# Row attention with residual, then a top-2 mixture-of-experts feed-forward

A Trainium2 kernel in raw Bass, and a series of changes to it. Each change is traced through the code, then its result is given.

The kernel handles 2304 tokens in 8 chunks of 288, software-pipelined over steps -3 to 8: each compute engine runs its own `step`, in which chunks n - 1 to n + 3 stand at different stages. PE writes projections, scores, attention output and expert counts into eight PSUM banks; ACT and DVE read them for channel norm, softmax, residual, token norm and top-2 gating. Pool scatters each chunk's rows, with id and gate, into the expert-sorted `slots`, from two `rows` buffers that `s_free` hands back. After the chunks, 52 tiles of 128 slots pass through the expert layers, and the two results per token are added to the residual. All order between engines comes from hand-placed semaphore waits on running counts.

## The inputs

The reference program's inputs, by name, type and shape:

~~~text
x: float32 [4, 128, 24, 24]
L0_conv_w_qkv: float32 [384, 128]
L0_conv_w_out: float32 [128, 128]
L0_conv_b_out: float32 [128]
L0_ffn_W_gate: float32 [128, 16]
L0_ffn_W1: float32 [16, 128, 256]
L0_ffn_W2: float32 [16, 256, 128]
~~~

## The kernel

This version passes the check below. Parts that the changes do not touch are left out, as marked.

~~~python
from contextlib import ExitStack
import numpy as np
import concourse.bass as bass
from concourse import mybir
F32 = mybir.dt.float32
BF16 = mybir.dt.bfloat16
I32 = mybir.dt.int32
U32 = mybir.dt.uint32
ALU = mybir.AluOpType
ACT = mybir.ActivationFunctionType
AX = mybir.AxisListType
P = 128
B, C, H, W = 4, 128, 24, 24
HEADS = 8
HD = C // HEADS
SCALE = HD ** -0.5
E = 16
HID = 256
NHALF = HID // P
EPS_C = 1e-6
EPS_T = 1e-5
TOK = B * H * W
RG = 4
WP = 32
GT = RG * W
NG = 3
CT = NG * GT
CR = NG * RG
NCH = TOK // CT
HF = 2
HQ = HEADS // HF
NP = HEADS // 2
TOPK = 2
TS = 128
CAP = TOK + TS
RW = C + 4
ID, GATE = C, C + 1
NT = (TOPK * TOK + E * (TS - 1)) // TS + 1
XB = 8
WB = 4
HEAD = NT % XB
LOOPS = NT // XB - 1
YROWS = TOPK * TOK
WARM = 10
KEEP = 3
IN_RANGE = "clamped where the tile table is worked out"
SKIP = 8192
def build(nc, x, w_qkv, w_out, b_out, w_gate, w1, w2, out):
    x_v = x.rearrange("b c h w -> c b (h w)")
    out_v = out.rearrange("b c h w -> c b (h w)")
    slots = nc.dram_tensor("slots", (E * CAP, RW), F32, kind="Internal").ap()
    y_rows = nc.dram_tensor("y_rows", (YROWS, C), F32, kind="Internal").ap()
    ctx = ExitStack()
    with ctx:
        def sb(name, shape, dt=F32):
            return ctx.enter_context(nc.sbuf_tensor(name, shape, dt))
        def sem(name):
            return ctx.enter_context(nc.semaphore(name))
# ... lines 59 to 153 left out
        NY = TOK // P
        FB = 4
        YB = [(m, min(m + FB, NY)) for m in range(0, NY, FB)]
# ... lines 157 to 159 left out
        ps = ctx.enter_context(nc.psum_tensor("ps", [P, 8 * 512], F32))
        def bank(i, n=512, p=P):
            return ps[0:p, i * 512:i * 512 + n]
        XC_Q, VAR_K, S0, AV0, V_B, PJ_B, TR_B, POS_B = 0, 1, 2, 4, 4, 5, 6, 7
        TL = ps[0:GT, TR_B * 512:TR_B * 512 + NG * (C + E)]
        POS = ps[0:GT, POS_B * 512:POS_B * 512 + NG * E]
        CNT = ps[0:P, POS_B * 512 + 64:POS_B * 512 + 64 + E]
        TAB = ps[0:P, POS_B * 512 + 128:POS_B * 512 + 128 + 3 * NT]
# ... lines 168 to 239 left out
        NCST = 12
        CREDIT = 1
        TPI = 2
        def has(k):
            return not isinstance(k, int) or 0 <= k < NCH
        def steps(eng, step):
            for n in range(-3, 1):
                step(n, n % 2)
            with eng.Fori(0, (NCH - 4) // 2) as i:
                for j in (1, 2):
                    step(i * 2 + j, j % 2)
            for n in range(NCH - 3, NCH + 1):
                step(n, n % 2)
        def tiles(eng, step, last=NT):
            for j in range(HEAD):
                step(0, j)
            with eng.Fori(0, LOOPS) as i:
                for j in range(HEAD, HEAD + XB):
                    step(i, j)
            for t in range(HEAD + LOOPS * XB, last):
                step(0, t)
        def used(i, j):
            return i * 16 + 16 * (j // XB + 1)
        block = ctx.enter_context(nc.Block())
        @block.sync
        def _(sp):
            sp.dma_start(wqkv_sb[:, :, :], w_qkv.rearrange("(a o) c -> o a c", a=3)).then_inc(s_win, 16)
            sp.dma_start(x_sb[:, 0:TOK // B], x_v[:, 0, :]).then_inc(s_xin[0], 16)
            sp.dma_start(x_sb[:, TOK // B:].rearrange("c (b n) -> c b n", b=B - 1),
                         x_v[:, 1:, :]).then_inc(s_xin[1], 16)
            sp.wait_ge(s_cstv, 2)
            sp.dma_start(slots.rearrange("(e p) w -> p e w", e=E)[0:TS, :, :],
                         pad_rows[:, :].unsqueeze(1).broadcast_to([P, E, RW])).then_inc(s_pre, 16)
            sp.wait_ge(s_xin[1], 16)
            sp.dma_start(w_sb[:, :, 0:HID], w1.rearrange("e d h -> d e h")).then_inc(s_wl, 16)
            for f in range(NHALF):
                sp.dma_start(w_sb[:, :, HID + f * C:HID + (f + 1) * C],
                             w2[:, f * P:(f + 1) * P, :].rearrange("e p d -> p e d")).then_inc(s_wl, 16)
            sp.sem_inc(s_free, TPI)
            with sp.Fori(0, NCH // TPI) as i:
                for c in range(TPI):
                    sp.wait_ge(s_scat[c], i * (16 * TOPK * NG) + 16 * TOPK * NG)
                    sp.sem_inc(s_free, 1)
            sp.wait_ge(s_tab, 1)
            sp.wait_ge(s_pre, 16)
            sp.wait_ge(s_scat[0], 16 * TOPK * NG * NCH // 2)
            sp.wait_ge(s_scat[1], 16 * TOPK * NG * NCH // 2)
            def load(off, i, j):
                sp.dma_start(xs[j % XB][:, :], slots[bass.DynSlice(off, TS), :]).then_inc(s_ld[j % XB], 16)
            def offsets(t, n):
                return nc.values_load_multi_w_load_instructions(
                    rowoff[0:1, bass.ds(t, n)], engines=(sp.engine,), min_val=0, max_val=E * CAP - TS,
                    skip_runtime_bounds_check_because=IN_RANGE)[1]
            for j0 in range(0, XB, 4):
                for j, off in enumerate(offsets(j0, 4)):
                    load(off, 0, j0 + j)
            def reload(i, j, off):
                t = i * XB + j
                sp.wait_ge(s_trx, t + 1)
                sp.wait_ge(s_ret, t + 1)
                load(off, i, j)
            for j, off in enumerate(offsets(XB, HEAD)):
                reload(0, j, off)
            with sp.Fori(0, LOOPS) as i:
                for j, off in enumerate(offsets(i * XB + HEAD + XB, XB)):
                    reload(i, HEAD + j, off)
            for b in range(XB):
                sp.wait_ge(s_ysc[b], 16 * len(range(b, NT, XB)))
            y_v = y_rows.rearrange("(k n p) d -> p k n d", k=TOPK, p=P)
            for b, (n0, n1) in enumerate(YB):
                for k in range(TOPK):
                    sp.dma_start(yk[:, k, n0 * C:n1 * C].rearrange("p (n d) -> p n d", d=C),
                                 y_v[:, k, n0:n1, :]).then_inc(s_yk[b], 16)
            for b in range(B):
                sp.wait_ge(s_fin, -(-(b + 1) * (TOK // B) // (FB * P)))
                sp.dma_start(out_v[:, b, :], fin[:, b * (TOK // B):(b + 1) * (TOK // B)]).then_inc(s_out, 16)
            sp.wait_ge(s_out, 16 * B)
        @block.gpsimd
        def _(pool):
            g = nc.gpsimd
            for free in (s_ids, s_tcp):
                pool.sem_inc(free, CREDIT)
            g.memset(chunk_step[:, :, :], float(CT))
            g.memset(ident[:, :], 0.0).then_inc(s_cst, 1)
            g.memset(tri[:, :], 0.0).then_inc(s_cst, 1)
            g.memset(hmask[:, :], 1.0).then_inc(s_cst, 1)
            pool.wait_ge(s_cst, 3)
            g.affine_select(out=ident[:, :], in_=ident[:, :], compare_op=ALU.not_equal, fill=1.0,
                            base=0, pattern=[[-1, P]], channel_multiplier=1).then_inc(s_cst, 1)
            g.affine_select(out=tri[:, :], in_=tri[:, :], compare_op=ALU.is_ge, fill=1.0,
                            base=0, pattern=[[-1, GT]], channel_multiplier=1).then_inc(s_cst, 1)
            g.affine_select(out=hmask[:, :], in_=hmask[:, :], compare_op=ALU.is_ge, fill=0.0,
                            base=0, pattern=[[-HD, HEADS]], channel_multiplier=1).then_inc(s_cst, 1)
            pool.wait_ge(s_cst, 6)
            g.affine_select(out=hmask[:, :], in_=hmask[:, :], compare_op=ALU.is_ge, fill=0.0,
                            base=HD - 1, pattern=[[HD, HEADS]], channel_multiplier=-1).then_inc(s_cst, 1)
            exact = dict(allow_small_or_imprecise_dtypes=True)
            g.iota(iota_e[:, :], pattern=[[1, E]], base=0, channel_multiplier=0, **exact).then_inc(s_cst, 1)
            g.iota(ebase[:, :], pattern=[[CAP, E]], base=0, channel_multiplier=0, **exact).then_inc(s_cst, 1)
            g.iota(ids[:, :, :], pattern=[[TOK, TOPK], [GT, NG]], base=0, channel_multiplier=1,
                   **exact).then_inc(s_cst, 1)
            g.iota(iota_s[:, :], pattern=[[0, 1]], base=0, channel_multiplier=TS, **exact).then_inc(s_cst, 1)
            g.iota(iota_p[:, :], pattern=[[0, 1]], base=0, channel_multiplier=1, **exact).then_inc(s_cst, 1)
            pool.wait_ge(s_pre, 16)
            def step(n, c):
                if has(n):
                    pool.wait_ge(s_t, n + 1)
                    pool.sem_inc(s_carrier, 1)
                    g.tensor_copy(t_sb[:, bass.ds(n * CT, CT)], tc[c][:, :]).then_inc(s_tcp, 1)
                m, o = n - 1, 1 - c
                if has(m):
                    pool.wait_ge(s_rows, m + 1)
                    pool.sem_inc(s_carrier, 1)
                    g.tensor_copy(rows[o][:, 1, :, 0:C], rows[o][:, 0, :, 0:C]).then_inc(s_rows2, 1)
                    pool.wait_ge(s_rows2, m + 1)
                    pool.wait_ge(s_meta, m + 1)
                    pool.sem_inc(s_carrier, 1)
                    for k in range(TOPK):
                        for gr in range(NG):
                            g.indirect_dma_start(
                                out=slots[:, :],
                                out_offset=bass.IndirectOffsetOnAxis(
                                    ap=dest[o][:, k * NG + gr:k * NG + gr + 1], axis=0),
                                in_=rows[o][:, k, gr, :], in_offset=None).then_inc(s_scat[o], 16)
                    g.tensor_tensor(ids[:, :, :], ids[:, :, :], chunk_step[:, :, :], ALU.add).then_inc(s_ids, 1)
            steps(pool, step)
            def scatter_outputs(i, j):
                b = j % XB
                pool.wait_ge(s_y, i * XB + j + 1)
                pool.sem_inc(s_carrier, 1)
                g.indirect_dma_start(
                    out=y_rows[:, :], out_offset=bass.IndirectOffsetOnAxis(ap=ret[b][:, 0:1], axis=0),
                    in_=y_sb[b][:, :], in_offset=None,
                    bounds_check=YROWS - 1, oob_is_err=False).then_inc(s_ysc[b], 16)
            tiles(pool, scatter_outputs)
        @block.scalar
        def _(act):
            a = nc.scalar
            act.dma_start(wout_sb[:, :], w_out).then_inc(s_win, 16)
            act.dma_start(wg[:, :], w_gate).then_inc(s_win, 16)
            act.dma_start(bo[:, :], b_out.rearrange("(c a) -> c a", a=1)).then_inc(s_win, 16)
            act.preload_act_table_set("natural_log_exp_and_others")
            act.wait_ge(s_cst, NCST)
            act.wait_ge(s_wtp, 1)
            a.activation(wT[:, :, :], bank(1).rearrange("p (a c) -> p a c", a=4), ACT.Copy).then_inc(s_wt, 1)
            act.wait_ge(s_wtp, 2)
            a.activation(wgc[:, :], bank(0, E), ACT.Copy).then_inc(s_wt, 1)
            def squares(k, c):
                act.wait_ge(s_xc, k + 1)
                a.activation(sq[c][:, :], bank(XC_Q, CT), ACT.Square).then_inc(s_sq, 1)
            def channel_rstd(k):
                act.wait_ge(s_var, k + 1)
                if not isinstance(k, int) or k > 0:
                    act.wait_ge(s_xn, k)
                a.activation(lnv[:, :], bank(VAR_K, CT), ACT.Ln, bias=eps_c[:, 0:1]).then_inc(s_lnv, 1)
                act.wait_ge(s_lnv, k + 1)
                a.activation(rstd[:, :], lnv[:, :], ACT.Exp, scale=-0.5).then_inc(s_rs, 1)
            def queries(k, c):
                act.wait_ge(s_qp, k + 1)
                a.activation(qs[c][:, :].rearrange("p (a w) -> p a w", w=WP)[:, :, 0:W],
                             bank(XC_Q, CT).rearrange("p (a w) -> p a w", w=W), ACT.Copy).then_inc(s_q, 1)
            def masked_keys(k, c):
                act.wait_ge(s_kp, k + 1)
                for hq in range(HQ):
                    last = a.activation(km[c][:, hq, :], bank(VAR_K, CT), ACT.Identity,
                                        bias=zero_c[:, 0:1], scale=kmask[:, hq:hq + 1])
                last.then_inc(s_km, 1)
            def values(k, c):
                act.wait_ge(s_vp, k + 1)
                a.activation(vs[c][:, :], bank(V_B, NG * C), ACT.Copy).then_inc(s_vs, 1)
            def exps(k, c):
                act.wait_ge(s_sub, k + 1)
                a.activation(ex[c][:, :, 0:W], es[c][:, :, :], ACT.Exp).then_inc(s_e, 1)
            def first_heads(n, c):
                act.wait_ge(s_av, n + 1)
                a.activation(av0[:, :].rearrange("p (r n) -> p r n", r=RG), av_view[:, :, 0, :], ACT.Identity,
                             bias=zero_c[:, 0:1], scale=pmask[:, 0:1]).then_inc(s_av0, 1)
            def token_rows(n):
                act.wait_ge(s_lg, n + 1)
                if not isinstance(n, int) or n > 0:
                    act.wait_ge(s_rows, n)
                a.activation(tl_sb[:, :], TL, ACT.Copy).then_inc(s_tl, 1)
            def token_rstd(m):
                act.wait_ge(s_bmv, m + 1)
                a.activation(lnv2[:, :], bmv[:, :, 1], ACT.Ln, bias=eps_t[0:GT, 0:1]).then_inc(s_lnv2, 1)
                act.wait_ge(s_lnv2, m + 1)
                a.activation(rstd2[:, :], lnv2[:, :], ACT.Exp, scale=-0.5).then_inc(s_rs2, 1)
            def normed_rows(m, c):
                act.wait_ge(s_st, m + 1)
                act.wait_ge(s_free, m + 1)
                for gr in range(NG):
                    last = a.activation(rows[c][:, 0, gr, 0:C], tl_sb[:, gr * (C + E):gr * (C + E) + C],
                                        ACT.Identity, bias=nmr[:, gr:gr + 1], scale=rstd2[:, gr:gr + 1])
                last.then_inc(s_rows, 1)
            def gate_exps(m):
                act.wait_ge(s_m0, m + 1)
                for gr in range(NG):
                    a.activation(junk[:, gr, :], lg[:, gr, :], ACT.Exp, bias=nm0[:, gr:gr + 1],
                                 accum_out=esum[:, gr:gr + 1])
                a.activation(e2[:, :], dm[:, :], ACT.Exp).then_inc(s_gx, 1)
            def step(n, c):
                o = 1 - c
                if has(n + 3):
                    squares(n + 3, o)
                if has(n + 3):
                    channel_rstd(n + 3)
                if has(n - 1):
                    token_rstd(n - 1)
                if has(n + 1):
                    exps(n + 1, o)
                if has(n):
                    first_heads(n, c)
                if has(n + 3):
                    queries(n + 3, o)
                if has(n - 1):
                    normed_rows(n - 1, o)
                if has(n + 3):
                    masked_keys(n + 3, o)
                if has(n + 2):
                    values(n + 2, c)
                if has(n):
                    token_rows(n)
                if has(n - 1):
                    gate_exps(n - 1)
            act.wait_ge(s_cstv, 2)
            steps(act, step)
            def take_xT(i, j):
                act.wait_ge(s_trx, i * XB + j + 1)
                a.activation(xT[j % 2][:, :], bank(j % 2, TS), ACT.Copy).then_inc(s_xT, 1)
            def gelu(i, j):
                act.wait_ge(s_h, i * XB + j + 1)
                a.activation(hT[j % 2][:, :, :].rearrange("p f s -> p (f s)"), bank(2 + j % 2, HID),
                             ACT.Gelu).then_inc(s_g, 1)
            def tile(i, j):
                last = isinstance(i, int)
                if not last or j + 2 < NT:
                    take_xT(i, j + 2)
                if not last or j + 1 < NT:
                    gelu(i, j + 1)
# ... lines 479 to 483 left out
        def _(dve):
# ... lines 485 to 499 left out
            v.tensor_reduce(pmask[:, :], hmask[:, :].rearrange("c (p a) -> c a p", a=2), AX.X,
                            ALU.add).then_inc(s_masks, 1)
            dve.wait_ge(s_masks, 3)
            v.tensor_tensor(kmask[:, :], hscale[:, 0, :], hscale[:, 1, :], ALU.add)
            v.tensor_scalar(cmat[:, :], ident[:, :], -1.0 / C, None, ALU.add).then_inc(s_cstv, 1)
            v.memset(ones[:, :], 1.0)
            v.memset(one_e[:, :], 1.0)
# ... lines 507 to 514 left out
            dve.wait_ge(s_cst, NCST)
            def layer_norm(k, c):
                dve.wait_ge(s_rs, k + 1)
                v.tensor_tensor(xn[c][:, :].rearrange("p (a w) -> p a w", w=WP)[:, :, 0:W],
                                bank(XC_Q, CT).rearrange("p (a w) -> p a w", w=W),
                                rstd[:, :].rearrange("p (a w) -> p a w", w=W), ALU.mult).then_inc(s_xn, 1)
            NS = HF * NG * HQ
            def row_max(k, c):
                dve.wait_ge(s_s, k + 1)
                v.tensor_reduce(mx[:, :].rearrange("p (f a) -> p f a", f=HF), s_view, AX.X,
                                ALU.max).then_inc(s_mx, 1)
                dve.wait_ge(s_mx, k + 1)
                v.tensor_tensor(es[c][:, :, :].rearrange("p (f a) j -> p f a j", f=HF), s_view,
                                mx[:, :].rearrange("p (f a) -> p f a", f=HF).unsqueeze(3)
                                .broadcast_to([P, HF, NG * HQ, W]), ALU.subtract).then_inc(s_sub, 1)
            def row_sum(k, c):
                dve.wait_ge(s_e, k + 1)
                v.tensor_reduce(den[:, :], ex[c][:, :, 0:W], AX.X, ALU.add).then_inc(s_den, 1)
                dve.wait_ge(s_den, k + 1)
                v.reciprocal(rden[:, :], den[:, :]).then_inc(s_rden, 1)
            def normalise(k, c):
                dve.wait_ge(s_rden, k + 1)
                v.tensor_tensor(ex[c][:, :, 0:W], ex[c][:, :, 0:W],
                                rden[:, :].unsqueeze(2).broadcast_to([P, NS, W]), ALU.mult).then_inc(s_nrm, 1)
            def turn(k, c):
                dve.wait_ge(s_nrm, k + 1)
                v.transpose(exT[c][:, :, :].rearrange("p a w -> p (a w)"),
                            ex[c][:, :, :].rearrange("p a w -> p (a w)")).then_inc(s_et, 1)
            def attn_out(n, c):
                dve.wait_ge(s_av0, n + 1)
                v.scalar_tensor_tensor(o_sb[c][:, :].rearrange("p (r n) -> p r n", r=RG), av_view[:, :, 1, :],
                                       pmask[:, 1:2], av0[:, :].rearrange("p (r n) -> p r n", r=RG),
                                       ALU.mult, ALU.add).then_inc(s_o, 1)
            def residual(n, c):
                dve.wait_ge(s_pj, n + 1)
                if not isinstance(n, int) or n >= 2:
                    dve.wait_ge(s_tcp, n - 1 + CREDIT)
                v.scalar_tensor_tensor(tc[c][:, :], bank(PJ_B, CT), bo[:, 0:1], x_sb[:, bass.ds(n * CT, CT)],
                                       ALU.add, ALU.add).then_inc(s_t, 1)
            def token_stats(m):
                dve.wait_ge(s_tl, m + 1)
                for gr in range(NG):
                    last = v.bn_stats(bst[:, gr, :], tl_sb[:, gr * (C + E):gr * (C + E) + C])
                last.then_inc(s_bst, 1)
                dve.wait_ge(s_win, 64)
                dve.wait_ge(s_bst, m + 1)
                for gr in range(NG):
                    last = v.bn_aggr(bmv[:, gr, :], bst[:, gr, :])
                last.then_inc(s_bmv, 1)
            def mean_term(m):
                dve.wait_ge(s_bmv, m + 1)
                dve.wait_ge(s_rs2, m + 1)
                v.scalar_tensor_tensor(nmr[:, :], bmv[:, :, 0], -1.0, rstd2[:, :], ALU.mult,
                                       ALU.mult).then_inc(s_st, 1)
            def logits(m):
                v.tensor_tensor(lg[:, :, :], tl_sb[:, :].rearrange("p (g e) -> p g e", g=NG)[:, :, C:],
                                rstd2[:, :].unsqueeze(2).broadcast_to([GT, NG, E]), ALU.mult).then_inc(s_lgs, 1)
            def top2(m):
                dve.wait_ge(s_win, 64)
                dve.wait_ge(s_lgs, m + 1)
                for gr in range(NG):
                    last = v.max(m8[:, gr, :], lg[:, gr, :])
                last.then_inc(s_m8, 1)
                dve.wait_ge(s_win, 64)
                dve.wait_ge(s_m8, m + 1)
                for gr in range(NG):
# ... lines 581 to 586 left out
                dve.wait_ge(s_idx, m + 1)
                v.tensor_tensor(oh[:, :, :].rearrange("p k (g e) -> p (k g) e", e=E),
                                iota_e[0:GT, :].unsqueeze(1).broadcast_to([GT, TOPK * NG, E]),
                                idx[:, :, :].rearrange("p k g -> p (k g)").unsqueeze(2)
                                .broadcast_to([GT, TOPK * NG, E]), ALU.is_equal).then_inc(s_oh, 1)
                dve.wait_ge(s_oh, m + 1)
                v.tensor_tensor(mt[:, :, :].rearrange("p g e -> p (g e)"), oh[:, 0, :], oh[:, 1, :],
                                ALU.add).then_inc(s_mt, 1)
            def slot_rows(m, c):
                dve.wait_ge(s_mt, m + 1)
                v.tensor_reduce(msum[:, :], mt[:, :, :].rearrange("p g e -> p e g"), AX.X,
                                ALU.add).then_inc(s_ms, 1)
                dve.wait_ge(s_pos, m + 1)
                v.tensor_tensor(posb[:, :].rearrange("p (g e) -> p g e", g=NG),
                                POS.rearrange("p (g e) -> p g e", g=NG),
                                ebase[0:GT, :].unsqueeze(1).broadcast_to([GT, NG, E]), ALU.add).then_inc(s_pb, 1)
                dve.wait_ge(s_ms, m + 1)
                v.tensor_tensor(macc[:, :], macc[:, :], msum[:, :], ALU.add).then_inc(s_ma, 1)
                dve.wait_ge(s_pb, m + 1 + CREDIT)
                v.tensor_tensor(prod[:, :, :], oh[:, :, :], posb[:, :].unsqueeze(1)
                                .broadcast_to([GT, TOPK, NG * E]), ALU.mult).then_inc(s_pr, 1)
                dve.wait_ge(s_ma, m + 1)
                v.tensor_copy(maccb[:, :], macc[:, :]).then_inc(s_macc, 1)
                dve.wait_ge(s_pr, m + 1)
                v.tensor_reduce(destf[:, :], prod[:, :, :].rearrange("p k (g e) -> p (k g) e", e=E), AX.X,
                                ALU.add).then_inc(s_df, 1)
                dve.wait_ge(s_gx, m + 1)
                v.reciprocal(rg[:, :], esum[:, :]).then_inc(s_rg, 1)
                dve.wait_ge(s_free, m + 1)
                dve.wait_ge(s_df, m + 1)
                v.tensor_copy(dest[c][:, :], destf[:, :])
                dve.wait_ge(s_ids, m + CREDIT)
                v.tensor_copy(rows[c][:, :, :, ID].bitcast(U32), ids[:, :, :])
                dve.wait_ge(s_rg, m + 1)
                v.tensor_copy(rows[c][:, 0, :, GATE], rg[:, :])
                v.tensor_tensor(rows[c][:, 1, :, GATE], rg[:, :], e2[:, :], ALU.mult).then_inc(s_meta, 1)
            def step(n, c):
                o = 1 - c
                if has(n - 1):
                    token_stats(n - 1)
                if has(n + 1):
                    row_max(n + 1, o)
                if has(n + 3):
                    layer_norm(n + 3, o)
                if has(n - 1):
                    mean_term(n - 1)
                if has(n - 1):
                    logits(n - 1)
                if has(n + 1):
                    row_sum(n + 1, o)
                if has(n):
                    attn_out(n, c)
                if has(n + 1):
                    normalise(n + 1, o)
                if has(n):
                    residual(n, c)
                if has(n - 1):
                    top2(n - 1)
                if has(n + 1):
                    turn(n + 1, o)
                if has(n - 1):
                    slot_rows(n - 1, o)
            dve.wait_ge(s_win, 64)
            steps(dve, step)
            step_no = [0]
            def then(*steps_of_one_level):
                for ins in steps_of_one_level:
                    ins.then_inc(s_v, 1)
                    step_no[0] += 1
                dve.wait_ge(s_v, step_no[0])
            dve.wait_ge(s_cnt, 1)
            then(v.tensor_copy(cnt[:, :], CNT),
                 v.tensor_scalar(nt_i[:, :], CNT, float(TS - 1), None, ALU.add))
# ... lines 660 to 677 left out
            v.tensor_scalar(vals[:, 2:3], list_row[:, :], start[:, 0:1], none[:, 0:1], ALU.subtract,
                            ALU.add).then_inc(s_facts, 1)
            dve.wait_ge(s_tabp, 1)
            v.tensor_copy(offs_i[:, :, :].rearrange("p a t -> p (a t)"), TAB[:, 0:2 * NT]).then_inc(s_tab, 1)
# ... lines 682 to 684 left out
            def ahead(off, i, j):
                b = j % XB
                dve.wait_ge(s_ld[b], used(i, j))
                if j >= XB:
                    dve.wait_ge(s_ysc[b], used(i, j - XB))
                elif not isinstance(i, int):
                    dve.wait_ge(s_ysc[b], i * 16)
                v.tensor_copy(gate[b][:, :], xs[b][:, GATE:GATE + 1])
                v.tensor_tensor(ret[b][:, :], xs[b][:, ID:ID + 1].bitcast(U32), skip[:, bass.ds(i * XB + j, 1)],
                                ALU.add).then_inc(s_ret, 1)
                v.tensor_copy(we[j % WB][:, :], w_flat[:, bass.ds(off, HID + NHALF * C)]).then_inc(s_we, 1)
            def expert_offsets(t, n):
                return nc.values_load_multi_w_load_instructions(
                    woff[0:1, bass.ds(t, n)], engines=(dve.engine,), min_val=0,
                    max_val=(E - 1) * (HID + NHALF * C), skip_runtime_bounds_check_because=IN_RANGE)[1]
            def gated(i, j):
                dve.wait_ge(s_yp, i * XB + j + 1)
                v.tensor_scalar(y_sb[j % XB][:, :], bank(6 + j % 2, C), gate[j % XB][:, :], None,
                                ALU.mult).then_inc(s_y, 1)
            def run(i, j0, offs):
                for j, off in enumerate(offs):
                    gated(i, j0 + j - 1)
                    ahead(off, i, j0 + j + 2)
# ... lines 708 to 718 left out
            def both(b, n0, n1):
                dve.wait_ge(s_yk[b], 16 * TOPK)
                v.tensor_tensor(ysum[:, n0 * C:n1 * C], yk[:, 0, n0 * C:n1 * C], yk[:, 1, n0 * C:n1 * C],
                                ALU.add).then_inc(s_ys, 1)
            def last_sum(b, n0, n1):
                dve.wait_ge(s_yt, b + 1)
                v.tensor_tensor(fin[:, n0 * P:n1 * P], ps[:, n0 * P:n1 * P], t_sb[:, n0 * P:n1 * P],
                                ALU.add).then_inc(s_fin, 1)
            both(0, *YB[0])
            for b in range(len(YB)):
                if b + 1 < len(YB):
                    both(b + 1, *YB[b + 1])
                last_sum(b, *YB[b])
        @block.tensor
        def _(pe):
            mm = nc.tensor.matmul
            pe.wait_ge(s_cstv, 1)
            for _ in range(WARM):
                mm(bank(7), zeros[:, 0:P], zeros[:, :], start=True, stop=True)
            pe.wait_ge(s_cst, NCST)
            pe.wait_ge(s_win, 64)
            for k in range(3):
                nc.tensor.transpose(ps[:, 512 + k * C:512 + (k + 1) * C], wqkv_sb[:, k, :], ident[:, :])
            nc.tensor.transpose(ps[:, 512 + 3 * C:512 + 4 * C], wout_sb[:, :], ident[:, :]).then_inc(s_wtp, 1)
            pe.wait_ge(s_cstv, 2)
            mm(bank(0, E), cmat[:, :], wg[:, :], start=True, stop=True).then_inc(s_wtp, 1)
            pe.wait_ge(s_wt, 2)
            pe.wait_ge(s_xin[0], 16)
            def centre(k):
                if isinstance(k, int) and k == 2:
                    pe.wait_ge(s_xin[1], 16)
                if not isinstance(k, int) or k > 0:
                    pe.wait_ge(s_q, k)
                mm(bank(XC_Q, CT), cmat[:, :], x_sb[:, bass.ds(k * CT, CT)], start=True,
                   stop=True).then_inc(s_xc, 1)
            def variance(k, c):
                pe.wait_ge(s_sq, k + 1)
                if not isinstance(k, int) or k > 0:
                    pe.wait_ge(s_km, k)
                mm(bank(VAR_K, CT), avg[:, :], sq[c][:, :], start=True, stop=True).then_inc(s_var, 1)
            def query_proj(k, c):
                pe.wait_ge(s_xn, k + 1)
                mm(bank(XC_Q, CT), wT[:, 0, :], xn[c][:, :].rearrange("p (a w) -> p a w", w=WP)[:, :, 0:W],
                   start=True, stop=True).then_inc(s_qp, 1)
            def key_proj(k, c):
                mm(bank(VAR_K, CT), wT[:, 1, :], xn[c][:, :].rearrange("p (a w) -> p a w", w=WP)[:, :, 0:W],
                   start=True, stop=True).then_inc(s_kp, 1)
            def value_rows(k, c):
                if isinstance(k, int) and k == 1:
                    pe.wait_ge(s_vs, 1)
                elif not isinstance(k, int) or k > 1:
                    pe.wait_ge(s_o, k - 1)
                for gr in range(NG):
                    last = mm(ps[:, V_B * 512 + gr * C:V_B * 512 + (gr + 1) * C], xn[c][:, gr * P:(gr + 1) * P],
                              wT[:, 2, :], start=True, stop=True)
                last.then_inc(s_vp, 1)
            def fill(k):
                for _ in range(k):
                    mm(ps[:, POS_B * 512 + 256:(POS_B + 1) * 512], zeros[:, 0:P], zeros[:, 0:256], start=True, stop=True)
            def keep_clock(k):
                pe.wait_ge(s_sub, k + 1)
                for _ in range(KEEP):
                    mm(bank(S0), zeros[:, 0:P], zeros[:, :], start=True, stop=True)
            def scores(k, c, gr):
                if gr == 0:
                    if not isinstance(k, int) or k > 0:
                        pe.wait_ge(s_sub, k)
                    pe.wait_ge(s_q, k + 1)
                    pe.wait_ge(s_km, k + 1)
                    pe.sem_inc(s_carrier, 1)
                for r in range(RG):
                    row = gr * RG + r
                    for f in range(HF):
                        col = (S0 + f) * 512 + gr * HQ * W
                        last = mm(ps[r * 32:(r + 1) * 32, col:col + HQ * W],
                                  qs[c][f * 64:(f + 1) * 64, row * WP:(row + 1) * WP],
                                  km[c][f * 64:(f + 1) * 64, :, row * W:(row + 1) * W],
                                  start=True, stop=True)
                if gr == NG - 1:
                    last.then_inc(s_s, 1)
            def attend_ready(n):
                pe.wait_ge(s_vs, n + 2 if has(n + 1) else n + 1)
                if not isinstance(n, int) or n > 0:
                    pe.wait_ge(s_tl, n)
                    pe.wait_ge(s_pb, n - 1 + CREDIT)
                pe.wait_ge(s_et, n + 1)
                pe.sem_inc(s_carrier, 1)
            def attend(n, c, gr):
                for p in range(NP):
                    for r in range(RG):
                        a0 = (2 * p // HQ) * NG * HQ + gr * HQ + 2 * p % HQ
                        out_ap = av_view[p * 32:(p + 1) * 32, r, :, gr * W:(gr + 1) * W]
                        last = mm(out_ap, vs[c][r * 32:(r + 1) * 32, gr * C + p * 32:gr * C + (p + 1) * 32],
                                  exT[c][r * 32:(r + 1) * 32, a0:a0 + 2, 0:W], start=True, stop=True)
                if gr == NG - 1:
                    last.then_inc(s_av, 1)
            def out_proj(n, c):
                pe.wait_ge(s_o, n + 1)
                mm(bank(PJ_B, CT), wT[:, 3, :],
                   o_sb[c][:, :].rearrange("p (r g i) -> p g r i", r=RG, g=NG), start=True, stop=True).then_inc(s_pj, 1)
            def token_major(n, c):
                pe.wait_ge(s_t, n + 1)
                for gr in range(NG):
                    last = mm(TL[:, gr * (C + E):(gr + 1) * (C + E)], tc[c][:, gr * GT:(gr + 1) * GT],
                              id_wg[:, :], start=True, stop=True)
                last.then_inc(s_lg, 1)
            def places(m):
                pe.wait_ge(s_macc, m + CREDIT)
                pe.wait_ge(s_mt, m + 1)
                for gr in range(NG):
                    col = POS[:, gr * E:(gr + 1) * E]
                    mm(col, ones[:, 0:GT], maccb[:, :], start=True, stop=False)
                    for before in range(gr):
                        mm(col, ones[:, 0:GT], mt[:, before, :], start=False, stop=False)
                    last = mm(col, tri[:, :], mt[:, gr, :], start=False, stop=True)
                last.then_inc(s_pos, 1)
            def counts():
                pe.wait_ge(s_macc, NCH + CREDIT)
                mm(CNT, ones[:, :], maccb[:, :], start=True, stop=True).then_inc(s_cnt, 1)
            def step(n, c):
                o = 1 - c
                if has(n + 1):
                    scores(n + 1, o, 1)
                if has(n + 1):
                    scores(n + 1, o, 2)
                if has(n + 3):
                    centre(n + 3)
                if has(n):
                    attend_ready(n)
                    attend(n, c, 0)
                if has(n + 3):
                    variance(n + 3, o)
                if has(n):
                    attend(n, c, 1)
                if has(n):
                    attend(n, c, 2)
                if has(n + 1):
                    keep_clock(n + 1)
                if has(n + 3):
                    query_proj(n + 3, o)
                if has(n + 3):
                    key_proj(n + 3, o)
                if has(n):
                    out_proj(n, c)
                if has(n + 2):
                    value_rows(n + 2, c)
                if has(n):
                    token_major(n, c)
                if has(n + 2):
                    scores(n + 2, c, 0)
                if has(n - 1):
                    places(n - 1)
                if isinstance(n, int) and n == NCH:
                    counts()
            steps(pe, step)
            pe.wait_ge(s_facts, 1)
            for k in range(3):
                last = mm(TAB[:, k * NT:(k + 1) * NT], vals[0:NT, k:k + 1].broadcast_to([NT, P]),
                          ident[0:NT, 0:NT], start=True, stop=True)
            last.then_inc(s_tabp, 1)
            def rows_T(i, j):
                pe.wait_ge(s_ld[j % XB], used(i, j))
                nc.tensor.transpose(bank(j % 2, TS), xs[j % XB][:, 0:C], ident[:, :]).then_inc(s_trx, 1)
            def hidden(i, j):
                pe.wait_ge(s_we, i * XB + j + 1)
                pe.wait_ge(s_xT, i * XB + j + 1)
                for f in range(NHALF):
                    last = mm(ps[:, (2 + j % 2) * 512 + f * TS:(2 + j % 2) * 512 + (f + 1) * TS],
                              we[j % WB][:, f * P:(f + 1) * P], xT[j % 2][:, :], start=True, stop=True)
                last.then_inc(s_h, 1)
            def outputs(i, j):
                if isinstance(i, int) and j == NT - 1:
                    pe.wait_ge(s_y, NT - 2)
                pe.wait_ge(s_g, i * XB + j + 1)
                for f in range(NHALF):
                    last = mm(bank(6 + j % 2, C), hT[j % 2][:, f, :],
                              we[j % WB][:, HID + f * C:HID + (f + 1) * C], start=(f == 0), stop=(f == NHALF - 1))
                last.then_inc(s_yp, 1)
            def tile(i, j):
                last = isinstance(i, int)
                if not last or j + 2 < NT:
                    rows_T(i, j + 2)
                if not last or j + 1 < NT:
                    hidden(i, j + 1)
                outputs(i, j)
# ... lines 904 to 913 left out
_INS = ["x", "L0_conv_w_qkv", "L0_conv_w_out", "L0_conv_b_out", "L0_ffn_W_gate", "L0_ffn_W1", "L0_ffn_W2"]
def kernel(**inputs):
# ... lines 916 to 919 left out
    for name in _INS:
        a = np.ascontiguousarray(inputs[name])
        arrays[f"in_{name}"] = a
        args.append(nc.dram_tensor(f"in_{name}", a.shape, mybir.dt.from_np(a.dtype), kind="ExternalInput").ap())
    out = nc.dram_tensor("out_x", (B, C, H, W), F32, kind="ExternalOutput").ap()
# ... lines 925 to 928 left out
~~~

## The check

Each version is built for the chip and then run in the instruction-level simulator with its race detector on. The run must end, and the outputs must be finite and agree with the reference within bounds. A version can fail by a data race (a PSUM bank conflict among them), a semaphore race, a deadlock, NaN or inf, wrong values, a read of memory that it has not written, or a refusal by the build. The simulator fills memory that was never written with NaN and refuses most reads of bytes that still belong to an earlier tile.

## Change 1, to the kernel above

~~~diff
--- before.py
+++ after.py
@@ -41,8 +41,8 @@
 HEAD = NT % XB
 LOOPS = NT // XB - 1
 YROWS = TOPK * TOK
-WARM = 10
-KEEP = 3
+WARM = 6
+KEEP = 2
 IN_RANGE = "clamped where the tile table is worked out"
 SKIP = 8192
 def build(nc, x, w_qkv, w_out, b_out, w_gate, w1, w2, out):
@@ -263,8 +263,8 @@
         block = ctx.enter_context(nc.Block())
         @block.sync
         def _(sp):
+            sp.dma_start(x_sb[:, 0:TOK // B], x_v[:, 0, :]).then_inc(s_xin[0], 16)
             sp.dma_start(wqkv_sb[:, :, :], w_qkv.rearrange("(a o) c -> o a c", a=3)).then_inc(s_win, 16)
-            sp.dma_start(x_sb[:, 0:TOK // B], x_v[:, 0, :]).then_inc(s_xin[0], 16)
             sp.dma_start(x_sb[:, TOK // B:].rearrange("c (b n) -> c b n", b=B - 1),
                          x_v[:, 1:, :]).then_inc(s_xin[1], 16)
             sp.wait_ge(s_cstv, 2)
@@ -348,10 +348,6 @@
                     g.tensor_copy(t_sb[:, bass.ds(n * CT, CT)], tc[c][:, :]).then_inc(s_tcp, 1)
                 m, o = n - 1, 1 - c
                 if has(m):
-                    pool.wait_ge(s_rows, m + 1)
-                    pool.sem_inc(s_carrier, 1)
-                    g.tensor_copy(rows[o][:, 1, :, 0:C], rows[o][:, 0, :, 0:C]).then_inc(s_rows2, 1)
-                    pool.wait_ge(s_rows2, m + 1)
                     pool.wait_ge(s_meta, m + 1)
                     pool.sem_inc(s_carrier, 1)
                     for k in range(TOPK):
@@ -380,10 +376,11 @@
             act.dma_start(bo[:, :], b_out.rearrange("(c a) -> c a", a=1)).then_inc(s_win, 16)
             act.preload_act_table_set("natural_log_exp_and_others")
             act.wait_ge(s_cst, NCST)
-            act.wait_ge(s_wtp, 1)
-            a.activation(wT[:, :, :], bank(1).rearrange("p (a c) -> p a c", a=4), ACT.Copy).then_inc(s_wt, 1)
-            act.wait_ge(s_wtp, 2)
-            a.activation(wgc[:, :], bank(0, E), ACT.Copy).then_inc(s_wt, 1)
+            def turned_weights():
+                act.wait_ge(s_wtp, 1)
+                a.activation(wT[:, :, :], bank(S0).rearrange("p (a c) -> p a c", a=4), ACT.Copy).then_inc(s_wt, 1)
+                act.wait_ge(s_wtp, 2)
+                a.activation(wgc[:, :], bank(S0 + 1, E), ACT.Copy).then_inc(s_wt, 1)
             def squares(k, c):
                 act.wait_ge(s_xc, k + 1)
                 a.activation(sq[c][:, :], bank(XC_Q, CT), ACT.Square).then_inc(s_sq, 1)
@@ -441,8 +438,9 @@
                 o = 1 - c
                 if has(n + 3):
                     squares(n + 3, o)
-                if has(n + 3):
                     channel_rstd(n + 3)
+                if isinstance(n, int) and n == -3:
+                    turned_weights()
                 if has(n - 1):
                     token_rstd(n - 1)
                 if has(n + 1):
@@ -593,6 +591,8 @@
                 v.tensor_tensor(mt[:, :, :].rearrange("p g e -> p (g e)"), oh[:, 0, :], oh[:, 1, :],
                                 ALU.add).then_inc(s_mt, 1)
             def slot_rows(m, c):
+                dve.wait_ge(s_rows, m + 1)
+                v.tensor_copy(rows[c][:, 1, :, 0:C], rows[c][:, 0, :, 0:C])
                 dve.wait_ge(s_mt, m + 1)
                 v.tensor_reduce(msum[:, :], mt[:, :, :].rearrange("p g e -> p e g"), AX.X,
                                 ALU.add).then_inc(s_ms, 1)
@@ -630,7 +630,6 @@
                     layer_norm(n + 3, o)
                 if has(n - 1):
                     mean_term(n - 1)
-                if has(n - 1):
                     logits(n - 1)
                 if has(n + 1):
                     row_sum(n + 1, o)
@@ -646,7 +645,6 @@
                     turn(n + 1, o)
                 if has(n - 1):
                     slot_rows(n - 1, o)
-            dve.wait_ge(s_win, 64)
             steps(dve, step)
             step_no = [0]
             def then(*steps_of_one_level):
@@ -736,14 +734,15 @@
             for _ in range(WARM):
                 mm(bank(7), zeros[:, 0:P], zeros[:, :], start=True, stop=True)
             pe.wait_ge(s_cst, NCST)
-            pe.wait_ge(s_win, 64)
-            for k in range(3):
-                nc.tensor.transpose(ps[:, 512 + k * C:512 + (k + 1) * C], wqkv_sb[:, k, :], ident[:, :])
-            nc.tensor.transpose(ps[:, 512 + 3 * C:512 + 4 * C], wout_sb[:, :], ident[:, :]).then_inc(s_wtp, 1)
             pe.wait_ge(s_cstv, 2)
-            mm(bank(0, E), cmat[:, :], wg[:, :], start=True, stop=True).then_inc(s_wtp, 1)
-            pe.wait_ge(s_wt, 2)
             pe.wait_ge(s_xin[0], 16)
+            def turn_weights():
+                pe.wait_ge(s_win, 64)
+                for k in range(3):
+                    nc.tensor.transpose(bank(S0)[:, k * C:(k + 1) * C], wqkv_sb[:, k, :], ident[:, :])
+                nc.tensor.transpose(bank(S0)[:, 3 * C:4 * C], wout_sb[:, :], ident[:, :]).then_inc(s_wtp, 1)
+                mm(bank(S0 + 1, E), cmat[:, :], wg[:, :], start=True, stop=True).then_inc(s_wtp, 1)
+                pe.wait_ge(s_wt, 2)
             def centre(k):
                 if isinstance(k, int) and k == 2:
                     pe.wait_ge(s_xin[1], 16)
@@ -772,9 +771,6 @@
                     last = mm(ps[:, V_B * 512 + gr * C:V_B * 512 + (gr + 1) * C], xn[c][:, gr * P:(gr + 1) * P],
                               wT[:, 2, :], start=True, stop=True)
                 last.then_inc(s_vp, 1)
-            def fill(k):
-                for _ in range(k):
-                    mm(ps[:, POS_B * 512 + 256:(POS_B + 1) * 512], zeros[:, 0:P], zeros[:, 0:256], start=True, stop=True)
             def keep_clock(k):
                 pe.wait_ge(s_sub, k + 1)
                 for _ in range(KEEP):
@@ -839,7 +835,6 @@
                 o = 1 - c
                 if has(n + 1):
                     scores(n + 1, o, 1)
-                if has(n + 1):
                     scores(n + 1, o, 2)
                 if has(n + 3):
                     centre(n + 3)
@@ -848,15 +843,15 @@
                     attend(n, c, 0)
                 if has(n + 3):
                     variance(n + 3, o)
+                if isinstance(n, int) and n == -3:
+                    turn_weights()
                 if has(n):
                     attend(n, c, 1)
-                if has(n):
                     attend(n, c, 2)
                 if has(n + 1):
                     keep_clock(n + 1)
                 if has(n + 3):
                     query_proj(n + 3, o)
-                if has(n + 3):
                     key_proj(n + 3, o)
                 if has(n):
                     out_proj(n, c)
~~~

The change moves the weight transposes and their copies into the first step on banks `S0` and `S0 + 1`, moves the second `rows` copy from Pool to `slot_rows`, reorders input loads, and trims waits and warm-up matmuls. Two things are to be checked: whether `turn_weights` and `turned_weights` finish without a wait cycle before `wT` is read, and whether `s_meta` alone covers every `rows` write the scatters read.

In step -3 PE runs `centre(0)`, `variance(0, o)`, `turn_weights`, then `query_proj(0, o)`. `variance` needs `s_sq` 1 from ACT's `squares`, which stands ahead of `turned_weights`. Four loads bring `s_win` to 64, `s_wtp` 1 and 2 release ACT's two copies, and `pe.wait_ge(s_wt, 2)` holds `query_proj`, the first reader of `wT`. ACT awaits `s_qp` only later, in `queries`, so no wait points back. Banks 2 and 3 are next written by `scores` in step -2, behind `s_wt` 2.

Of what the scatters read, each chunk writes columns 0:C of both halves, `ID` and `GATE`. ACT awaits `s_free` at m + 1, writes half 0 and raises `s_rows`. DVE awaits `s_rows`, so its copy, ahead of its own `s_free` wait, still follows the buffer's earlier scatters. It copies half 1, writes `ID` and `GATE`, and raises `s_meta` on its last write. VectorE's queue is strict FIFO (the Trainium skill, "PSUM — Partial Sum Buffer"), so `s_meta` stands behind every write.

`residual` reads `bo` without the dropped `s_win` wait, but it awaits `s_pj`, and `out_proj` follows PE's wait for 64.

Verdict: it passes the check.

Result: the version passed the check.

## Change 2, to the kernel above

~~~diff
--- before.py
+++ after.py
@@ -42,7 +42,7 @@
 LOOPS = NT // XB - 1
 YROWS = TOPK * TOK
 WARM = 10
-KEEP = 3
+KEEP = 2
 IN_RANGE = "clamped where the tile table is worked out"
 SKIP = 8192
 def build(nc, x, w_qkv, w_out, b_out, w_gate, w1, w2, out):
@@ -772,8 +772,8 @@
                     last = mm(ps[:, V_B * 512 + gr * C:V_B * 512 + (gr + 1) * C], xn[c][:, gr * P:(gr + 1) * P],
                               wT[:, 2, :], start=True, stop=True)
                 last.then_inc(s_vp, 1)
-            def fill(k):
-                for _ in range(k):
+            def fill(n, k):
+                for _ in range(k if isinstance(n, int) and not has(n + 3) else 0):
                     mm(ps[:, POS_B * 512 + 256:(POS_B + 1) * 512], zeros[:, 0:P], zeros[:, 0:256], start=True, stop=True)
             def keep_clock(k):
                 pe.wait_ge(s_sub, k + 1)
@@ -844,12 +844,18 @@
                 if has(n + 3):
                     centre(n + 3)
                 if has(n):
+                    fill(n, 4)
+                if has(n):
                     attend_ready(n)
                     attend(n, c, 0)
+                if has(n):
+                    fill(n, 8)
                 if has(n + 3):
                     variance(n + 3, o)
                 if has(n):
                     attend(n, c, 1)
+                if has(n):
+                    fill(n, 4)
                 if has(n):
                     attend(n, c, 2)
                 if has(n + 1):
~~~

The change lowers `KEEP` to 2 and gives `fill` a step argument, calling it three times around the `attend` groups in the last steps. Two things are to be checked: whether the `fill` ahead of `attend_ready` is ordered after the DVE's read of `POS` in bank `POS_B`, and whether the columns `fill` writes hold nothing of `POS`, `CNT` or `TAB` still needed.

`fill` issues matmuls where n is a Python int and `has(n + 3)` is false, so first in step 5. PE's step 4 ends with `places(3)`, whose last matmul raises `s_pos` to 4 and releases DVE's `posb` add in `slot_rows` for chunk 3, a read of `POS` in bank 7. Step 5 opens with `scores` groups 1 and 2 of chunk 6, which carry no wait, and `centre` is skipped. Then come four `fill` matmuls into bank 7.

PE's latest `s_pb` wait is in `attend_ready(4)`, for 4 - 1 + CREDIT = 4, the count DVE reaches with chunk 2. The wait for 5, which covers chunk 3, stands behind the new `fill`. `places(3)` awaited `s_mt`, raised before the add. Nothing orders the write after that read.

The columns are disjoint: `fill` takes 256 to 511, `POS` 0 to 47, `CNT` 64 to 79, and `TAB` is written after all steps. That does not help: the Trainium skill, "PSUM — Partial Sum Buffer", has two engines on one bank and quadrant collide at any address.

Verdict: it fails with a data race.

Result: the version failed with a data race.

~~~text
PsumBankConflict: PSUM bank conflict (core 0): PE WRITE(ps) and the earlier DVE READ(ps) both use PSUM bank 7, partitions 0-31, and nothing orders them: the earlier instruction is DVE instruction #190 and engine PE is only synchronized with DVE instructions through #187. Two engines may not access one 2048-byte PSUM bank within the same 32-partition quadrant at the same time, reads included and whether or not their bytes overlap (here partitions 0-95 on DVE and 0-127 on PE): the bank is one single-ported RAM per partition and the hardware does not arbitrate. On trn2 the NEFF runs to completion and NRT reports TRAINIUM_NC_ERROR_TYPE_PSUM_COLLISION (NRT_EXEC_COMPLETED_WITH_ERR, code 1004), a colliding read can return corrupted data and a colliding Activation or DVE write is mostly dropped; measured for every pairing of a PE write, an Activation read or write and a DVE read or write in one block, clean across quadrants and across banks. Order the two with a semaphore wait, or put them on different banks. (neuron-cc's scheduler fences such pairs, in a pass concourse does not run; Tile serializes the accesses to each PSUM bank.)
[cut]
~~~

## Change 3, on top of change 1

~~~diff
--- before.py
+++ after.py
@@ -348,6 +348,10 @@
                     g.tensor_copy(t_sb[:, bass.ds(n * CT, CT)], tc[c][:, :]).then_inc(s_tcp, 1)
                 m, o = n - 1, 1 - c
                 if has(m):
+                    pool.wait_ge(s_rows, m + 1)
+                    pool.sem_inc(s_carrier, 1)
+                    g.tensor_copy(rows[o][:, 1, :, 0:C], rows[o][:, 0, :, 0:C]).then_inc(s_rows2, 1)
+                    pool.wait_ge(s_rows2, m + 1)
                     pool.wait_ge(s_meta, m + 1)
                     pool.sem_inc(s_carrier, 1)
                     for k in range(TOPK):
@@ -438,6 +442,7 @@
                 o = 1 - c
                 if has(n + 3):
                     squares(n + 3, o)
+                if has(n + 3):
                     channel_rstd(n + 3)
                 if isinstance(n, int) and n == -3:
                     turned_weights()
@@ -630,6 +635,7 @@
                     layer_norm(n + 3, o)
                 if has(n - 1):
                     mean_term(n - 1)
+                if has(n - 1):
                     logits(n - 1)
                 if has(n + 1):
                     row_sum(n + 1, o)
@@ -847,11 +853,17 @@
                     turn_weights()
                 if has(n):
                     attend(n, c, 1)
+                if has(n + 2):
+                    scores(n + 2, c, 0)
+                if has(n):
                     attend(n, c, 2)
-                if has(n + 1):
-                    keep_clock(n + 1)
+                if has(n + 2):
+                    scores(n + 2, c, 1)
+                if has(n + 2):
+                    scores(n + 2, c, 2)
                 if has(n + 3):
                     query_proj(n + 3, o)
+                if has(n + 3):
                     key_proj(n + 3, o)
                 if has(n):
                     out_proj(n, c)
@@ -859,8 +871,6 @@
                     value_rows(n + 2, c)
                 if has(n):
                     token_major(n, c)
-                if has(n + 2):
-                    scores(n + 2, c, 0)
                 if has(n - 1):
                     places(n - 1)
                 if isinstance(n, int) and n == NCH:
~~~

The change adds a Pool copy into the second half of `rows`, drops the `keep_clock` call, and places all three `scores` groups of chunk n+2 around the last `attend` group. Two things are to be checked: whether each chunk's `scores` groups run and raise `s_s` exactly once before `row_max`, and whether all writes of `rows[o][:, 1, :, 0:C]` are ordered against each other and the scatters.

The new calls run `scores` groups 0, 1 and 2 of chunk n + 2 in step n. The lines `scores(n + 1, o, 1)` and `scores(n + 1, o, 2)` still stand at the top of the step. For chunk 0, step -2 writes all three groups and raises `s_s` to 1, which releases DVE's `row_max(0, o)`, a read of banks 2 and 3. PE's remaining wait on DVE in step -2 is `s_xn` 2 in `query_proj`, raised by `layer_norm` of chunk 1, which DVE runs before `row_max` of chunk 0.

Step -1 then opens with `scores(0, o, 1)`. Waits exist only under `if gr == 0:`, so PE rewrites bank 2, columns 96 to 191, while DVE may be reducing those columns. Group 2 also raises `s_s` a second time, so later `row_max` waits pass early.

`rows[o][:, 1, :, 0:C]` has a second fault. Pool's copy and the DVE copy in `slot_rows` both wait only for `s_rows` at m + 1 and neither waits for the other. Chunk 0 reaches it in step 1, after the PSUM race of step -1.

Verdict: it fails with a data race.

Result: the version failed with a data race.

~~~text
PsumBankConflict: PSUM bank conflict (core 0): PE WRITE(ps) and the earlier DVE READ(ps) both use PSUM bank 2, partitions 0-31, and nothing orders them: the earlier instruction is DVE instruction #28 and engine PE is only synchronized with DVE instructions through #27. Two engines may not access one 2048-byte PSUM bank within the same 32-partition quadrant at the same time, reads included and whether or not their bytes overlap (here partitions 0-127 on DVE and 0-31 on PE): the bank is one single-ported RAM per partition and the hardware does not arbitrate. On trn2 the NEFF runs to completion and NRT reports TRAINIUM_NC_ERROR_TYPE_PSUM_COLLISION (NRT_EXEC_COMPLETED_WITH_ERR, code 1004), a colliding read can return corrupted data and a colliding Activation or DVE write is mostly dropped; measured for every pairing of a PE write, an Activation read or write and a DVE read or write in one block, clean across quadrants and across banks. Order the two with a semaphore wait, or put them on different banks. (neuron-cc's scheduler fences such pairs, in a pass concourse does not run; Tile serializes the accesses to each PSUM bank.)
[cut]
~~~

## Change 4, to the kernel above

~~~diff
--- before.py
+++ after.py
@@ -353,7 +353,7 @@
                     g.tensor_copy(rows[o][:, 1, :, 0:C], rows[o][:, 0, :, 0:C]).then_inc(s_rows2, 1)
                     pool.wait_ge(s_rows2, m + 1)
                     pool.wait_ge(s_meta, m + 1)
-                    pool.sem_inc(s_carrier, 1)
+                    g.tensor_tensor(ids[:, :, :], ids[:, :, :], chunk_step[:, :, :], ALU.add).then_inc(s_ids, 1)
                     for k in range(TOPK):
                         for gr in range(NG):
                             g.indirect_dma_start(
@@ -361,7 +361,6 @@
                                 out_offset=bass.IndirectOffsetOnAxis(
                                     ap=dest[o][:, k * NG + gr:k * NG + gr + 1], axis=0),
                                 in_=rows[o][:, k, gr, :], in_offset=None).then_inc(s_scat[o], 16)
-                    g.tensor_tensor(ids[:, :, :], ids[:, :, :], chunk_step[:, :, :], ALU.add).then_inc(s_ids, 1)
             steps(pool, step)
             def scatter_outputs(i, j):
                 b = j % XB
@@ -439,14 +438,14 @@
                 a.activation(e2[:, :], dm[:, :], ACT.Exp).then_inc(s_gx, 1)
             def step(n, c):
                 o = 1 - c
+                if has(n - 1):
+                    token_rstd(n - 1)
                 if has(n + 3):
                     squares(n + 3, o)
+                if has(n + 1):
+                    exps(n + 1, o)
                 if has(n + 3):
                     channel_rstd(n + 3)
-                if has(n - 1):
-                    token_rstd(n - 1)
-                if has(n + 1):
-                    exps(n + 1, o)
                 if has(n):
                     first_heads(n, c)
                 if has(n + 3):
@@ -626,12 +625,12 @@
                     token_stats(n - 1)
                 if has(n + 1):
                     row_max(n + 1, o)
-                if has(n + 3):
-                    layer_norm(n + 3, o)
                 if has(n - 1):
                     mean_term(n - 1)
                 if has(n - 1):
                     logits(n - 1)
+                if has(n + 3):
+                    layer_norm(n + 3, o)
                 if has(n + 1):
                     row_sum(n + 1, o)
                 if has(n):
@@ -772,30 +771,26 @@
                     last = mm(ps[:, V_B * 512 + gr * C:V_B * 512 + (gr + 1) * C], xn[c][:, gr * P:(gr + 1) * P],
                               wT[:, 2, :], start=True, stop=True)
                 last.then_inc(s_vp, 1)
-            def fill(k):
-                for _ in range(k):
-                    mm(ps[:, POS_B * 512 + 256:(POS_B + 1) * 512], zeros[:, 0:P], zeros[:, 0:256], start=True, stop=True)
             def keep_clock(k):
                 pe.wait_ge(s_sub, k + 1)
                 for _ in range(KEEP):
                     mm(bank(S0), zeros[:, 0:P], zeros[:, :], start=True, stop=True)
-            def scores(k, c, gr):
-                if gr == 0:
-                    if not isinstance(k, int) or k > 0:
-                        pe.wait_ge(s_sub, k)
-                    pe.wait_ge(s_q, k + 1)
-                    pe.wait_ge(s_km, k + 1)
-                    pe.sem_inc(s_carrier, 1)
-                for r in range(RG):
-                    row = gr * RG + r
-                    for f in range(HF):
-                        col = (S0 + f) * 512 + gr * HQ * W
-                        last = mm(ps[r * 32:(r + 1) * 32, col:col + HQ * W],
-                                  qs[c][f * 64:(f + 1) * 64, row * WP:(row + 1) * WP],
-                                  km[c][f * 64:(f + 1) * 64, :, row * W:(row + 1) * W],
-                                  start=True, stop=True)
-                if gr == NG - 1:
-                    last.then_inc(s_s, 1)
+            def scores(k, c):
+                if not isinstance(k, int) or k > 0:
+                    pe.wait_ge(s_sub, k)
+                pe.wait_ge(s_q, k + 1)
+                pe.wait_ge(s_km, k + 1)
+                pe.sem_inc(s_carrier, 1)
+                for gr in range(NG):
+                    for r in range(RG):
+                        row = gr * RG + r
+                        for f in range(HF):
+                            col = (S0 + f) * 512 + gr * HQ * W
+                            last = mm(ps[r * 32:(r + 1) * 32, col:col + HQ * W],
+                                      qs[c][f * 64:(f + 1) * 64, row * WP:(row + 1) * WP],
+                                      km[c][f * 64:(f + 1) * 64, :, row * W:(row + 1) * W],
+                                      start=True, stop=True)
+                last.then_inc(s_s, 1)
             def attend_ready(n):
                 pe.wait_ge(s_vs, n + 2 if has(n + 1) else n + 1)
                 if not isinstance(n, int) or n > 0:
@@ -833,23 +828,25 @@
                     last = mm(col, tri[:, :], mt[:, gr, :], start=False, stop=True)
                 last.then_inc(s_pos, 1)
             def counts():
-                pe.wait_ge(s_macc, NCH + CREDIT)
-                mm(CNT, ones[:, :], maccb[:, :], start=True, stop=True).then_inc(s_cnt, 1)
+                pe.wait_ge(s_macc, NCH - 1 + CREDIT)
+                pe.wait_ge(s_mt, NCH)
+                mm(CNT, ones[:, :], maccb[:, :], start=True, stop=False)
+                for gr in range(NG):
+                    last = mm(CNT, ones[:, :], mt[:, gr, :], start=False, stop=gr == NG - 1)
+                last.then_inc(s_cnt, 1)
             def step(n, c):
                 o = 1 - c
                 if has(n + 1):
-                    scores(n + 1, o, 1)
-                if has(n + 1):
-                    scores(n + 1, o, 2)
-                if has(n + 3):
-                    centre(n + 3)
+                    scores(n + 1, o)
                 if has(n):
                     attend_ready(n)
                     attend(n, c, 0)
                 if has(n + 3):
-                    variance(n + 3, o)
+                    centre(n + 3)
                 if has(n):
                     attend(n, c, 1)
+                if has(n + 3):
+                    variance(n + 3, o)
                 if has(n):
                     attend(n, c, 2)
                 if has(n + 1):
@@ -864,12 +861,10 @@
                     value_rows(n + 2, c)
                 if has(n):
                     token_major(n, c)
-                if has(n + 2):
-                    scores(n + 2, c, 0)
+                if isinstance(n, int) and n == NCH:
+                    counts()
                 if has(n - 1):
                     places(n - 1)
-                if isinstance(n, int) and n == NCH:
-                    counts()
             steps(pe, step)
             pe.wait_ge(s_facts, 1)
             for k in range(3):
~~~

The change advances the `ids` add ahead of the scatters, issues `scores` whole, reorders several steps, and computes `counts` before the last `places` from `maccb` plus `mt`. Two things are to be checked: whether the scatters still start only after `s_rows2` and `s_meta` without the `s_carrier` increment, and whether `counts` reads `maccb` without the last chunk and leaves `CNT` intact through `places`.

In Pool's stream `pool.wait_ge(s_rows2, m + 1)` and `pool.wait_ge(s_meta, m + 1)` precede the `ids` add, and the six scatters follow it. The removed `s_carrier` increment was no wait; GpSimd's queue is strict FIFO, so the scatters stay behind both waits. DVE's copy out of `ids` precedes the instruction that raises `s_meta`, so the earlier add cannot overtake that read. The scatters read `rows` and `dest`, not `ids`. In the reordered steps, the whole `scores(n + 1, o)` and `attend_ready(n)`, now ahead of `centre`, wait on counts that ACT and DVE raise in earlier steps, and `token_rstd`, now first in ACT's step, waits on `token_stats`, first in DVE's, so no wait cycle arises.

`counts` awaits `s_macc` 8, which is `maccb` through chunk 6, and `s_mt` 8, chunk 7's `mt`; its four matmuls sum both. DVE rewrites `maccb` for chunk 7 only after `s_pos` 8, raised by `places(7)`, and matmuls complete in program order, so `counts` has read it by then. `s_macc` 8 also follows DVE's `POS` read of chunk 6 in bank 7. `places(7)` writes columns 0 to 47; `CNT` holds 64 to 79. Its `start=True` clears the bank's written bits, not its data (the Trainium skill, "PSUM — Partial Sum Buffer"), so `CNT` stays intact for DVE.

Verdict: it passes the check.

Result: the version passed the check.

## Change 5, on top of change 1

~~~diff
--- before.py
+++ after.py
@@ -348,6 +348,10 @@
                     g.tensor_copy(t_sb[:, bass.ds(n * CT, CT)], tc[c][:, :]).then_inc(s_tcp, 1)
                 m, o = n - 1, 1 - c
                 if has(m):
+                    pool.wait_ge(s_rows, m + 1)
+                    pool.sem_inc(s_carrier, 1)
+                    g.tensor_copy(rows[o][:, 1, :, 0:C], rows[o][:, 0, :, 0:C]).then_inc(s_rows2, 1)
+                    pool.wait_ge(s_rows2, m + 1)
                     pool.wait_ge(s_meta, m + 1)
                     pool.sem_inc(s_carrier, 1)
                     for k in range(TOPK):
@@ -438,6 +442,7 @@
                 o = 1 - c
                 if has(n + 3):
                     squares(n + 3, o)
+                if has(n + 3):
                     channel_rstd(n + 3)
                 if isinstance(n, int) and n == -3:
                     turned_weights()
@@ -591,8 +596,6 @@
                 v.tensor_tensor(mt[:, :, :].rearrange("p g e -> p (g e)"), oh[:, 0, :], oh[:, 1, :],
                                 ALU.add).then_inc(s_mt, 1)
             def slot_rows(m, c):
-                dve.wait_ge(s_rows, m + 1)
-                v.tensor_copy(rows[c][:, 1, :, 0:C], rows[c][:, 0, :, 0:C])
                 dve.wait_ge(s_mt, m + 1)
                 v.tensor_reduce(msum[:, :], mt[:, :, :].rearrange("p g e -> p e g"), AX.X,
                                 ALU.add).then_inc(s_ms, 1)
@@ -630,6 +633,7 @@
                     layer_norm(n + 3, o)
                 if has(n - 1):
                     mean_term(n - 1)
+                if has(n - 1):
                     logits(n - 1)
                 if has(n + 1):
                     row_sum(n + 1, o)
@@ -835,6 +839,7 @@
                 o = 1 - c
                 if has(n + 1):
                     scores(n + 1, o, 1)
+                if has(n + 1):
                     scores(n + 1, o, 2)
                 if has(n + 3):
                     centre(n + 3)
@@ -847,11 +852,13 @@
                     turn_weights()
                 if has(n):
                     attend(n, c, 1)
+                if has(n):
                     attend(n, c, 2)
                 if has(n + 1):
                     keep_clock(n + 1)
                 if has(n + 3):
                     query_proj(n + 3, o)
+                if has(n + 3):
                     key_proj(n + 3, o)
                 if has(n):
                     out_proj(n, c)
~~~

The change moves the copy into the second half of `rows` from `slot_rows` back to Pool, between waits on `s_rows` and `s_rows2`, and splits some merged conditions. Two things are to be checked: whether the scatters start only after both Pool's copy and the DVE's `ID` and `GATE` writes, and whether the DVE's writes to `rows` follow the buffer's earlier scatters without a wait on `s_rows`.

ACT's `normed_rows` fills half 0 of the buffer and raises `s_rows`. Pool awaits `s_rows` at m + 1, copies half 0 into half 1, raises `s_rows2` and awaits it at m + 1. It then awaits `s_meta` at m + 1, which DVE raises on its second `GATE` write, behind the `ID` copy and the first `GATE` write in DVE's strict FIFO queue. The six scatters come after all three waits, so every column written for the chunk is complete. Pool's copy and DVE's writes touch different columns, 0:C against `ID` and `GATE`.

In `slot_rows`, `dve.wait_ge(s_free, m + 1)` stands ahead of the writes to `dest[c]` and `rows[c]`. SP starts `s_free` at 2 and adds 1 after each `s_scat[c]` wait. Chunk 2 needs 3, which follows `s_scat[0]` at 96, all six scatters of chunk 0 at 16 each. Chunk 7 needs 8, behind `s_scat[1]` at 288, chunks 1, 3 and 5. ACT awaits the same `s_free` count before raising `s_rows`, so Pool's copy is covered too. The split conditions test the same predicate.

Verdict: it passes the check.

Result: the version passed the check.
